# A change to a kernel

A Trainium2 kernel in Tile. Each change is traced through the code before it is run; then its result is given, and at the end why.

## The inputs

From the reference program:

~~~python
kernel_name = 'mk_conv_attn_hybrid_d2_conv_nhwc96_2d6478'
~~~

The reference program's inputs, by name, type and shape:

~~~text
x: float32 [32, 56, 56, 96]
L0_conv_Wr: float32 [96, 4]
L0_conv_br: float32 [4]
L0_conv_Wpw: float32 [4, 96, 384]
L0_conv_bpw: float32 [4, 384]
L0_conv_Wdw: float32 [4, 3, 3, 384]
L0_conv_bdw: float32 [4, 384]
L0_conv_Wpwl: float32 [4, 384, 96]
L0_conv_bpwl: float32 [4, 96]
L0_conv_g1: float32 [384]
L0_conv_b1: float32 [384]
L0_conv_m1: float32 [384]
L0_conv_v1: float32 [384]
L0_conv_g2: float32 [384]
L0_conv_b2: float32 [384]
L0_conv_m2: float32 [384]
L0_conv_v2: float32 [384]
L0_conv_g3: float32 [96]
L0_conv_b3: float32 [96]
L0_conv_m3: float32 [96]
L0_conv_v3: float32 [96]
L1_attn_w1: float32 [192, 96]
L1_attn_bn1_gamma: float32 [192]
L1_attn_bn1_beta: float32 [192]
L1_attn_bn1_mean: float32 [192]
L1_attn_bn1_var: float32 [192]
L1_attn_r: float32 [192, 192]
L1_attn_i: float32 [192, 192]
L1_attn_rb: float32 [192]
L1_attn_ib: float32 [192]
L1_attn_w2: float32 [96, 192]
L1_attn_bn2_gamma: float32 [96]
L1_attn_bn2_beta: float32 [96]
L1_attn_bn2_mean: float32 [96]
L1_attn_bn2_var: float32 [96]
L1_ffn_W1: float32 [384, 96]
L1_ffn_b1: float32 [384]
L1_ffn_W2: float32 [96, 384]
L1_ffn_b2: float32 [96]
~~~

## The kernel

This version passes the check below. Parts that the changes do not touch are left out, as marked.

~~~python
from contextlib import ExitStack
import numpy as np
import concourse.bass as bass
import concourse.tile as tile
from concourse import mybir
from concourse._compat import with_exitstack
from concourse.masks import make_identity
F32 = mybir.dt.float32
F16 = mybir.dt.float16
E5M2 = mybir.dt.float8e5
AF = mybir.ActivationFunctionType
ALU = mybir.AluOpType
AX = mybir.AxisListType
NE = 4
C = 96
M = 384
NC3 = M // 128
S = 56
N = S * S
CH = 192
K1 = S // 2 + 1
NQ = S // 2
PA = 4 * K1
SP64 = 64
KR = 2 * K1
PB = 2 * S
NS = 4
SW = S // NS
SQ = SW // 2
FWD = [(0, 8), (8, 8), (16, 8), (24, 4)]
T = SW * S
TH = T // 2
BW = 8
TB = BW * S
G = 4
WAVES = (
    (((0, 0), (0, 1), (0, 2), (0, 3)), ((1, 0), (1, 1), (1, 2), (1, 3))),
    (((0, 4), (0, 5), (0, 6), (1, 6)),),
)
ON_VECTOR = (((2, 0, 4),), ((2, 4, 3), (1, 4, 2)))
TURN = {at: q for p in WAVES for wave in p for q, at in enumerate(wave)}
NPE = 2
GK = 8
NX1 = 4
GROUPS = [(0, 16), (16, 13)]
NKIND = 3
NSTK = 9 * NC3 + 2 * NC3 + 1
NMIX = NSTK + NPE * (G - 1)
EPS_CONV = 1e-3
EPS_ATTN = 1e-5
EPS_LN = 1e-5
ROWS = {}
_at = 0
for _name, _n in [
    ("g1", M), ("v1", M), ("g3", C), ("v3", C), ("ag", CH), ("ab", CH), ("am", CH), ("av", CH),
    ("cg", C), ("cv", C), ("br", NE),
]:
    ROWS[_name] = (_at, _at + _n)
    _at += _n
NROWS = _at
VECS = {}
_at = 0
for _name, _n in [
    ("g1", 3), ("b1", 3), ("m1", 3), ("v1", 3), ("g2", 3), ("b2", 3), ("m2", 3), ("v2", 3),
    ("g3", 1), ("b3", 1), ("m3", 1), ("v3", 1), ("cg", 1), ("cb", 1), ("cm", 1), ("cv", 1),
    ("rd", 2), ("id", 2), ("rb", 2), ("ib", 2), ("fb1", 3), ("fb2", 1),
]:
    VECS[_name] = (_at, _at + _n)
    _at += _n
NVECS = _at
PE, DVE, ACT, POOL, SP = "PE", "DVE", "ACT", "POOL", "SP"
class Stream:
    def __init__(self, name, priority, gen, ready):
        self.name, self.priority, self.gen, self.ready = name, priority, gen, ready
        self.engine, self.after, self.takes = None, (), {}
    def wants(self, asked):
        if isinstance(asked, str):
            asked = (asked,)
        self.engine = asked[0]
        self.after = list(asked[1]) if len(asked) > 1 else []
        takes = asked[2] if len(asked) > 2 else ()
        if isinstance(takes, int):
            takes = ("ps",) * takes
        elif isinstance(takes, str):
            takes = (takes,)
        self.takes = {tag: takes.count(tag) for tag in takes}
class Plan:
    TAIL = {PE: 0.2, DVE: 0.12, ACT: 0.14, POOL: 0.1, SP: 0.0}
    SLACK = {PE: 0.05, DVE: 0.2, ACT: 0.1, POOL: 1.2, SP: 0.0}
    def __init__(self, **buffers):
        self.free = dict.fromkeys((PE, DVE, ACT, POOL, SP), 0.0)
        self.now = self.ready = 0.0
        self.events = {}
        self.streams = []
        self.buffers = {tag: [0.0] * n for tag, n in buffers.items()}
        self.busy = dict.fromkeys(self.free, 0.0)
        self.port = {DVE: (0.0, 0.0), POOL: (0.0, 0.0)}
        self.gap = (0.0, 0.0)
    def tick(self, engine, us, port=False):
        start = max(self.free[engine], self.ready)
        if port:
            lo, hi = self.port[POOL if engine == DVE else DVE]
            if lo <= start < hi:
                start = hi
            self.port[engine] = (start, start + us)
        self.free[engine] = start + us
        self.now = max(self.now, start + us + self.TAIL[engine])
        self.busy[engine] += us
    def done(self, *key, late=0.0):
        self.events[key] = self.now + late
    def release(self, tag="ps", at=None):
        self.buffers[tag].append(self.now if at is None else at)
        self.buffers[tag].sort()
    def release_after(self, n, used):
        used.append(self.now)
        if len(used) == n:
            self.release(at=max(used))
    def idle(self):
        (lo, hi), self.gap = self.gap, (0.0, 0.0)
        return hi - lo
    def spawn(self, name, priority, gen):
        stream = Stream(name, priority, gen, self.now)
        self.streams.append(stream)
        self._advance(stream)
    def _advance(self, stream):
        engine = stream.engine
        try:
            stream.wants(next(stream.gen))
        except StopIteration:
            self.streams.remove(stream)
        same = engine == stream.engine and engine != DVE
        stream.ready = self.free[engine] if same else self.now
    def run(self):
        while self.streams:
            best = None
            for stream in self.streams:
                if any(len(self.buffers[tag]) < n for tag, n in stream.takes.items()):
                    continue
                ready = stream.ready
                missing = False
                for key in stream.after:
                    at = self.events.get(key)
                    if at is None:
                        missing = True
                        break
                    ready = max(ready, at)
                if missing:
                    continue
                for tag, n in stream.takes.items():
                    ready = max(ready, self.buffers[tag][n - 1])
                at = max(ready, self.free[stream.engine] + self.SLACK[stream.engine])
                key = (at, stream.priority, ready)
                if best is None or key < best[0]:
                    best = key, ready, stream
            if best is None:
                raise RuntimeError(
                    "no stream can go on: "
                    + "; ".join(
                        f"{s.name} {[k for k in s.after if k not in self.events]} {s.takes}"
                        for s in self.streams
                    )
                )
            _, ready, stream = best
            has = self.free[PE]
            for tag, n in stream.takes.items():
                has = max(has, self.buffers[tag][n - 1])
                del self.buffers[tag][:n]
            self.gap = (has, ready) if stream.engine == PE else (0.0, 0.0)
            self.now = self.ready = ready
            self._advance(stream)
def _size(ap):
    return int(np.prod(ap.shape[1:]))
class Engine:
    def __init__(self, plan, engine, namespace, port=False):
        self.plan, self.engine, self.namespace, self.port = plan, engine, namespace, port
        self.loaded = []
    @property
    def behind(self):
        self.plan.ready = max(self.plan.ready, self.plan.now)
        return self
# ... lines 181 to 228 left out
):
    nc = tc.nc
    NB = x.shape[0]
    plan = None
    cp = ctx.enter_context(tc.tile_pool(name="const", bufs=1))
    psp = ctx.enter_context(tc.tile_pool(name="ps", bufs=4, space=bass.MemoryType.PSUM))
    dram = ctx.enter_context(tc.tile_pool(name="dram", bufs=2, space=bass.MemoryType.DRAM))
    def const(shape, dt, name):
        return cp.tile(shape, dt, tag=name, name=name)
    def psum(name):
        ps = psp.tile([128, 1024], F32, tag="ps", name=name)
        if plan is not None:
            for _ in range(min(40, int((plan.idle() - 0.3) / 0.19))):
                nc.tensor.matmul(ps[:PB, 0:PB], dftb_s, dftb_s, start=True, stop=True)
        return ps
    xpad = [const([C, (S + 2) * S], F32, f"x_{i}") for i in range(2)]
    xs = [xpad[b % 2][:, S : S + N] for b in range(NB)]
# ... lines 246 to 251 left out
    mixp = ctx.enter_context(tc.tile_pool(name="mix", bufs=2))
    prep = tc.tile_pool(name="prep", bufs=1)
    pp = prep.__enter__()
    row_s = pp.tile([128, NROWS], F32, tag="row_s", name="row_s")
# ... lines 256 to 272 left out
    f1 = pp.tile([C, M], F32, tag="f1", name="f1")
    nc.sync.dma_start(f1, fw1t)
    f2 = pp.tile([128, NC3, C], F32, tag="f2", name="f2")
    nc.sync.dma_start(f2, fw2t)
    w2_s = const([128, NKIND, 2, C], F32, "w2_s")
    nc.gpsimd.memset(w2_s, 0.0)
    nl_s = const([128, 4, NKIND], F32, "nl_s")
    lo = VECS["rd"][0]
    in_vecs = vecs[:, lo : lo + 8].rearrange("p (n h) -> p n h", h=2)
    for kind in range(NKIND):
        at = 128 * kind
# ... lines 284 to 299 left out
        at = SP64 * r + 8
# ... lines 301 to 303 left out
    ones = const([C, 128], F32, "ones")
# ... lines 305 to 307 left out
    def vec(name):
        lo, hi = VECS[name]
        return vec_s[:, lo:hi]
    def turned(q):
        return (slice(32 * q, 128), slice(0, 128 - 32 * q)), (slice(0, 32 * q), slice(128 - 32 * q, 128))
# ... lines 313 to 318 left out
    dc = const([128, 2, 2], F32, "dc")
    nrd = const([128, NKIND], F32, "nrd")
# ... lines 321 to 325 left out
    def row(name, p=128):
        lo, hi = ROWS[name]
        return row_s[:p, lo:hi]
    def bn_scale(to, gamma, var, eps):
        nc.vector.tensor_scalar_add(to, var, eps)
        nc.scalar.activation(to, to, AF.Sqrt)
        nc.vector.reciprocal(to, to)
        nc.vector.tensor_mul(to, to, gamma)
# ... lines 334 to 337 left out
    s1row = pp.tile([C, M], F32, tag="s1row", name="s1row")
    bn_scale(s1row, row("g1", C), row("v1", C), EPS_CONV)
    s3row = pp.tile([128, C], F32, tag="s3row", name="s3row")
    bn_scale(s3row, row("g3"), row("v3"), EPS_CONV)
    sarow = pp.tile([128, CH], F32, tag="sarow", name="sarow")
    bn_scale(sarow, row("ag"), row("av"), EPS_ATTN)
    scrow = pp.tile([128, C], F32, tag="scrow", name="scrow")
# ... lines 345 to 349 left out
    for kind in range(NKIND):
        for j in range(2):
            nc.vector.tensor_mul(w2_s[:, kind, j, :], w2_s[:, kind, j, :], scrow)
    mean_m = pp.tile([C, C], F32, tag="mean_m", name="mean_m")
    nc.gpsimd.memset(mean_m, 1.0 / C)
    center_m = pp.tile([C, C], F32, tag="center_m", name="center_m")
# ... lines 356 to 363 left out
    for h, (at, n) in enumerate(((0, 128), (128, CH - 128))):
# ... lines 365 to 383 left out
    def bn_shift(to, beta, mean, scale, tag):
        tmp = pp.tile(list(mean.shape), F32, tag=tag, name=tag)
        nc.vector.tensor_mul(tmp, mean, scale)
        nc.vector.tensor_sub(to, beta, tmp)
# ... lines 388 to 395 left out
        for to, at in turned(q):
# ... lines 397 to 400 left out
    dfta_all = pp.tile([128, NQ, PA], F32, tag="dfta_all", name="dfta_all")
# ... lines 402 to 406 left out
    for r in range(2):
        at = slice(SP64 * r, SP64 * r + SP64)
# ... lines 409 to 411 left out
        )
    dftc_s = const([PB, PB], F32, "dftc_s")
    nc.sync.dma_start(dftc_s, dftc)
    dftd_s = const([PA, NQ, PB], F32, "dftd_s")
    nc.sync.dma_start(dftd_s, dftd)
    nc.vector.tensor_copy(fw1, f1, saturate=False)
    nc.vector.tensor_copy(fw2, f2, saturate=False)
    q1 = pp.tile([128, NC3], E5M2, tag="q1", name="q1")
    nc.vector.tensor_copy(q1, vec("fb1"), saturate=False)
    nc.vector.tensor_copy(fb1, q1)
    q2 = pp.tile([128, 1], E5M2, tag="q2", name="q2")
    nc.vector.tensor_copy(q2, vec("fb2"), saturate=False)
    nc.vector.tensor_copy(fb2, q2)
    prep.__exit__(None, None, None)
    sp = ctx.enter_context(tc.tile_pool(name="strip", bufs=1))
    diag = [[const([128, 9, 32], F32, f"diag_{i}_{c}") for c in range(NPE)] for i in range(2)]
    hp = [const([128, G * BW + 2, S + 2], F32, f"hp_{c}") for c in range(NC3)]
    for t in hp:
        nc.gpsimd.memset(t, 0.0)
    g2 = const([PB, max(nk + nk % 2 for _, nk in GROUPS), CH], F32, "g2")
    nc.gpsimd.memset(g2, 0.0)
    h2 = [const([128, G * TB], F32, f"h2_{c}") for c in range(NC3)]
    def slots(ps, p, n, width, used):
        return ps[:p, 0 : n * width].rearrange("p (n w) -> p n w", w=width)[:, :, 0:used]
    def halves(ps, p, n=TH):
        return slots(ps, p, 2, 512, n)
    def as_halves(ap):
        return ap.rearrange("p (j t) -> p j t", j=2)
    plan = Plan(ps=4, mir=2, zo=1, h16=4, x1=NX1)
    V, W, A, P, Q = (
        Engine(plan, DVE, nc.vector), Engine(plan, DVE, nc.vector, True), Engine(plan, ACT, nc.scalar),
        Engine(plan, POOL, nc.gpsimd), Engine(plan, SP, nc.sync),
    )
    def mm(to, lhsT, rhs, start=True, stop=True, share=1):
        n, m = _size(to), _size(lhsT)
        if rhs.dtype == F32:
            us = 2 * max(0.00084 * n + 0.004, 0.00088 * m)
        else:
            us = 0.00042 * n + 0.004
        plan.tick(PE, us / share)
        nc.tensor.matmul(to, lhsT, rhs, start=start, stop=stop)
    def transpose(to, ap, eye):
        plan.tick(PE, 0.083)
        nc.tensor.transpose(to, ap, eye)
    def arrives(nbytes, *key):
        plan.done(*key, late=1.4 + nbytes / 220e3)
    mixed, small_of, wk2s, gds, yds, zs, x1s = {}, {}, {}, {}, {}, {}, {}
    def loads():
        for b in range(NB):
            yield SP, [(key, b - 2, s) for s in range(NS) for key in ("x read", "x1 by") if b >= 2]
            if b:
                Q.dma_start(xs[b], x[b])
            arrives(4 * C * N if b else 0, "x", b)
    def mixing():
        for b in range(NB):
            yield DVE, [("x", b)] + [("x1", b - 2, s) for s in range(NS) if b >= 2]
            pooled = mixp.tile([C, 1], F32, tag="pooled", name=f"pooled_{b}")
            V.tensor_reduce(pooled, xs[b], AX.X, ALU.add)
            pool_b = mixp.tile([C, 128], F32, tag="pool_b", name=f"pool_b_{b}")
            V.behind.tensor_scalar(pool_b, ones, pooled, 1.0 / N, ALU.mult, ALU.mult)
            rw = mixp.tile([128, NE + 1], F32, tag="rw", name=f"rw_{b}")
            yield POOL
            P.memset(rw[:, NE : NE + 1], 1.0)
            yield PE, (), 1
            ps = psum(f"ps_rw_{b}")
            mm(ps[:, 0:NE], pool_b, wr_s)
            yield DVE
            V.tensor_add(rw[:, 0:NE], ps[:, 0:NE], br_s)
            plan.release()
            yield ACT
            A.activation(rw[:, 0:NE], rw[:, 0:NE], AF.Sigmoid)
            yield DVE
            wk = mixp.tile([C, M], F32, tag="wk", name=f"wk_{b}")
            V.tensor_scalar_mul(wk, wpw_s[:, 0, :], rw[:C, 0:1])
            for e in range(1, NE):
                W.behind.scalar_tensor_tensor(wk, wpw_s[:, e, :], rw[:C, e : e + 1], wk, ALU.mult, ALU.add)
            yield DVE
            by = rw.rearrange("p (k e) -> p k e", k=1)
            prod = mixp.tile([128, NMIX, NE + 1], F32, tag="prod", name=f"prod_{b}", bufs=1)
            W.tensor_mul(prod, stk_s, by.to_broadcast([128, NMIX, NE + 1]))
            small = mixp.tile([128, NMIX], F32, tag="small", name=f"small_{b}")
            V.behind.tensor_reduce(small, prod, AX.X, ALU.add)
            mixed[b] = wk
            small_of[b] = small
            plan.done("wk", b)
            for c in range(NPE):
                plan.spawn("diagonals", 3, diagonals(b, c))
            yield DVE
            wk2 = mixp.tile([128, NC3, C], F32, tag="wk2", name=f"wk2_{b}")
            V.tensor_scalar_mul(wk2, wpwl_s[:, 0], rw[:, 0:1])
            for e in range(1, NE):
                W.behind.scalar_tensor_tensor(wk2, wpwl_s[:, e], rw[:, e : e + 1], wk2, ALU.mult, ALU.add)
            yield SP
            wk2s[b] = [wk2]
            for q in range(1, G):
                wk2q = mixp.tile([128, NPE, C], F32, tag=f"wk2_{q}", name=f"wk2_{b}_{q}")
                for to, at in turned(q):
                    Q.dma_start(wk2q[to], wk2[at, 0:NPE])
                wk2s[b].append(wk2q)
            arrives(4 * 3 * 128 * NPE * C, "wk2", b)
    def diagonals(b, c):
        yield POOL, [("dwt", b - 2, 1, 0)] * (b >= 2)
        taps = small_of[b][:, 9 * c : 9 * c + 9].rearrange("p (t k) -> p t k", k=1)
        P.tensor_mul(
            diag[b % 2][c],
            ident32.rearrange("p (k j) -> p k j", k=1).to_broadcast([128, 9, 32]),
            taps.to_broadcast([128, 9, 32]),
        )
        plan.done("diag", b, c)
    def parts_of_all():
        for b in range(NB):
            for p in range(2):
                yield b, p, ((b, 0) if p else (b - 1, 1)) if (b, p) != (0, 0) else None
    def readers(b, p, c):
        on_pe = [("dwt", b, p, i) for i, w in enumerate(WAVES[p]) if c in [at[0] for at in w]]
        return on_pe + [("dwv", b, p, c)] * (c in [at[0] for at in ON_VECTOR[p]])
    def expansion():
        for b, p, before in parts_of_all():
            xb = xpad[b % 2]
            for c in (2, 0, 1):
                for part, (at, ns) in enumerate((((0, (9, 9)), (18, (8, 8))), ((0, (8, 8)), (16, (9,))))[p]):
                    yield PE, [("wk", b)] + (readers(*before, c) if before else []), 1
                    wk = mixed[b]
                    ps = psum(f"ps_pw_{b}_{p}_{c}_{part}")
                    for j, n in enumerate(ns):
                        lo = (G * BW * p + at + j * n) * S
                        mm(
                            ps[:, 512 * j : 512 * j + n * S],
                            wk[:, 128 * c : 128 * c + 128],
                            xb[:, lo : lo + n * S],
                        )
                    plan.spawn("evac pw", 3, expanded(b, p, c, part, at, ns, ps))
            plan.done("exp", b, p)
# ... lines 545 to 558 left out
    def convolved_tensor():
        for b, p, before in parts_of_all():
            for i, wave in enumerate(WAVES[p]):
                needs = [("prj", *before)] if before else []
                for c in {c for c, _ in wave}:
                    needs += [("hp", b, p, c, 0), ("hp", b, p, c, 1), ("diag", b, c)]
                yield PE, needs, 2
                ps = [psum(f"ps_dw_{b}_{p}_{i}_{u}") for u in range(2)]
                for t in range(9):
                    w, h = divmod(t, 3)
                    for q, (c, k) in enumerate(wave):
                        for g in range(G):
                            at = slice(32 * g, 32 * g + 32)
                            to = 32 * ((g + q) % G)
                            bank = 512 * (q % 2)
                            lo = BW * (k % G) + w
                            mm(
                                ps[q // 2][to : to + 32, bank : bank + TB],
                                diag[b % 2][c][at, t, :],
                                hp[c][at, lo : lo + BW, h : h + S],
                                start=(t == 0),
                                stop=(t == 8),
                                share=12.7,
                            )
                plan.tick(PE, 0.4)
                plan.done("dwt", b, p, i)
                plan.spawn("evac dw", 6, convolved(b, p, i, wave, ps))
    def convolved(b, p, i, wave, ps):
        for q, (c, k) in enumerate(wave):
            yield ACT
            at = NSTK + NPE * (q - 1) + c if q else 10 * NC3 + c
            A.activation(
                h2[c][:, TB * (k % G) : TB * (k % G) + TB],
                ps[q // 2][:, 512 * (q % 2) : 512 * (q % 2) + TB],
                AF.Relu,
                bias=small_of[b][:, at : at + 1],
            )
            if q % 2:
                plan.release()
        plan.done("h2t", b, p, i)
    def convolved_vector():
        for b, p, before in parts_of_all():
            for c, k0, nk in ON_VECTOR[p]:
                at = k0 % G
                to = h2[c][:, TB * at : TB * (at + nk)]
                to3 = to.rearrange("p (w h) -> p w h", h=S)
                needs = [("hp", b, p, c, 0), ("hp", b, p, c, 1)]
                if before:
                    needs.append(("prj", *before))
                for t in range(9):
                    yield (ACT if t == 0 else DVE), needs
                    small = small_of[b]
                    w, h = divmod(t, 3)
                    seen = hp[c][:, BW * at + w : BW * (at + nk) + w, h : h + S]
                    weight = small[:, 9 * c + t : 9 * c + t + 1]
                    if t == 0:
                        A.activation(to3, seen, AF.Copy, scale=weight)
                    else:
                        W.scalar_tensor_tensor(to3, seen, weight, to3, ALU.mult, ALU.add)
                plan.done("dwv", b, p, c)
                yield ACT
                k = 10 * NC3 + c
                A.activation(to, to, AF.Relu, bias=small[:, k : k + 1])
                plan.done("h2v", b, p, c)
    def projection():
        for b, p, _ in parts_of_all():
            needs = [("h2t", b, p, i) for i in range(len(WAVES[p]))] + [("wk2", b)]
            needs += [("h2v", b, p, c) for c, *_ in ON_VECTOR[p]]
            for s, blocks in (((0, (0, 1)), (1, (2, 3))), ((2, (4, 5)), (3, (6,))))[p]:
                yield PE, needs + [("exp", b, 1)] * (s == 1), 1
                ps = psum(f"ps_pwl_{b}_{s}")
                for c in range(NC3):
                    for j, k in enumerate(blocks):
                        at = TB * (k % G)
                        mm(
                            ps[:C, 512 * j : 512 * j + TB],
                            wk2s[b][TURN.get((c, k), 0)][:, c, :],
                            h2[c][:, at : at + TB],
                            start=(c == 0),
                            stop=(c == NC3 - 1),
                        )
                plan.spawn("evac prj", 6, projected(b, s, blocks, ps))
            plan.done("prj", b, p)
    def projected(b, s, blocks, ps):
# ... lines 643 to 652 left out
        if b not in x1s:
            x1s[b] = dram.tile([C, N], F32, tag="x1", name=f"x1_{b}", bufs=3)
        at = slice(blocks[0] * TB, (blocks[-1] + 1) * TB)
        Q.dma_start(x1s[b][:, at], xs[b][:, at])
        arrives(4 * C * n * TB, "x1 by", b, s)
    def moments(name, xt, lo, n, who, out, kept=None):
        ps = psum(f"ps_t_{name}")
# ... lines 660 to 662 left out
        seen = slots(ps, PB, n, 128, C)
# ... lines 664 to 669 left out
        st = sp.tile([PB, 8, 6], F32, tag=f"st_{who}", name=f"st_{name}")[:, 0:n]
        for q in range(n):
            V.bn_stats(st[:, q, :], seen[:, q, :])
        dm = sp.tile([PB, 2, 8], F32, tag=f"dm_{who}", name=f"dm_{name}")[:, :, 0:n]
# ... lines 674 to 685 left out
        rstd = sp.tile([np_, 8], F32, tag=f"rstd_{who}", name=f"rstd_{name}")[:, 0:n]
        A.activation(rstd, v, AF.Sqrt, bias=eps_ln[:np_], scale=1.0 / C)
# ... lines 688 to 692 left out
    def forward(parity):
        for b in range(NB):
            for s in range(parity, NS, 2):
                yield PE, [("x1", b, s)] + [("g2 read", b - 2)] * (b >= 2), 1
                if b not in gds:
                    gds[b] = dram.tile([2, SP64, NQ, CH], F32, tag="gd", name=f"gd_{b}")
# ... lines 699 to 702 left out
                for q0 in range(0, n, 4):
# ... lines 704 to 717 left out
                    ha = sp.tile([128, 4, CH], F32, tag=f"ha{parity}", name=f"ha_{b}_{s}_{q0}")
# ... lines 719 to 730 left out
                    for q in range(0, 4, 2):
                        for odd in range(2):
                            for r in range(2):
# ... lines 734 to 736 left out
                                mm(
                                    ps[SP64 * c : SP64 * c + SP64, to : to + CH],
                                    dfta_s[at, lo + q0 + q + odd, :],
                                    ha[at, q + odd, :],
# ... lines 741 to 743 left out
                    g = sp.tile([128, 4, CH], F32, tag=f"g{parity}", name=f"g_{b}_{s}_{q0}")
                    A.copy(
                        g.rearrange("p (j o) m -> p o j m", o=2),
                        ps.rearrange("p (o j w) -> p o j w", o=2, j=2)[:, :, :, 0:CH],
                    )
                    plan.release()
                    yield SP
                    at = lo + q0
                    for c in range(2):
                        Q.dma_start(gd[c, :, at : at + 4, :], g[SP64 * c : SP64 * c + SP64])
                arrives(8 * SP64 * 4 * CH, "g", b, s)
    def frequency_loads():
        n = 0
        for b in range(NB):
            for i, (k0, nk) in enumerate(GROUPS):
                yield SP, [("g", b, s) for s in range(NS)] + [("g2", n - 1)] * (n >= 1)
                for c in range(2):
                    Q.dma_start(
                        g2[S * c : S * c + S, 0:nk, :],
                        gds[b][c, 2 * k0 : 2 * (k0 + nk)].rearrange("(k i) q m -> (i q) k m", i=2),
                    )
                arrives(4 * PB * nk * CH, "g2 here", n)
                n += 1
            plan.done("g2 read", b)
    def frequencies():
        n = 0
        flat = g2.rearrange("p k m -> p (k m)")
        for b in range(NB):
            for i, (k0, nk) in enumerate(GROUPS):
                for kind in range(NKIND):
                    yield PE, [("g2 here", n)] + [("z read", n - 1)] * (n >= 1), 1
                    ps = psum(f"ps_b_{b}_{k0}_{kind}")
                    size = (nk + (kind < 2)) // 2
                    for j in range(size):
                        at = 2 * CH * j + 128 * kind
                        mm(ps[:, 128 * j : 128 * j + PB], flat[:, at : at + 128], dftb_s)
                    plan.spawn("nonlinearity", 4, nonlinearity(n, b, k0, size, kind, ps))
                plan.done("g2", n)
                plan.spawn("spectrum", 4, spectrum(n, b, i, k0, nk))
                n += 1
    def nonlinearity(n, b, k0, nk, kind, ps):
        rd, idg, rb, ib = (nl_s[:, j, kind : kind + 1] for j in range(4))
        nr = nrd[:, kind : kind + 1]
        re = slots(ps, 128, nk, 128, S)
        im = ps[:, 0 : nk * 128].rearrange("p (n w) -> p n w", w=128)[:, :, S:PB]
        yield ACT
        zt = sp.tile([128, GK, PB], F32, tag=f"z_{kind}", name=f"z_{b}_{k0}_{kind}")
        zs[n, kind] = zt
        zr, zi = zt[:, 0:nk, 0:S], zt[:, 0:nk, S:PB]
        A.activation(zi, re, AF.Identity, scale=idg, bias=ib)
        first = k0 == 0 and kind < 2
        if first:
            A.activation(zr, re, AF.Identity, scale=rd, bias=rb)
            yield DVE
            n0 = CH - 128 if kind else 128
            at0 = zt[:n0, 0, 0 : S + 1 : S]
            V.tensor_add(at0, at0, dc[:n0, kind, :])
        yield ACT, (), "mir"
        used = []
        m = sp.tile([128, GK, PB], F32, tag="mir", name=f"mir_{b}_{k0}_{kind}", bufs=2)
        mr, mi = m[:, 0:nk, 0:S], m[:, 0:nk, S:PB]
        plan.spawn("imaginary parts", 0, imaginary_parts(n, kind, im, zi, mi, rd, nr, used))
        if not first:
            A.activation(zr, re, AF.Identity, scale=rd, bias=rb)
        A.activation(mr, im, AF.Abs, scale=idg)
        plan.release_after(2, used)
        yield POOL
        P.tensor_add(mr, mr, zr)
        yield ACT, [("im", n, kind)]
        A.activation(m[:, 0:nk, :], m[:, 0:nk, :], AF.Relu)
        yield DVE
        W.scalar_tensor_tensor(zr, zr, 2.0, mr, ALU.mult, ALU.max)
        W.scalar_tensor_tensor(zi, zi, 0.0, mi, ALU.max, ALU.subtract)
        plan.release("mir")
        plan.done("z", n, kind)
    def imaginary_parts(n, kind, im, zi, mi, rd, nr, used):
        yield DVE
        V.scalar_tensor_tensor(mi, im, nr, zi, ALU.mult, ALU.add)
        V.behind.scalar_tensor_tensor(zi, im, rd, zi, ALU.mult, ALU.add)
        plan.release_after(2, used)
        plan.done("im", n, kind)
    def spectrum(n, b, i, k0, nk):
        for at in range(0, nk, GK):
            some = min(GK, nk - at)
            needs = [("z", n, kind) for kind in range(NKIND)] + [("y", n - 1)] * (n >= 1)
            yield PE, needs + [("yt read", b - 2, s) for s in range(NS) if b >= 2], 1
            if b not in yds:
                yds[b] = dram.tile([PA, NQ, C], F32, tag="yd", name=f"yd_{b}")
            ps = psum(f"ps_w2_{b}_{k0}_{at}")
            for k in range(0, some, 2):
                w, j = min(2, some - k), (at + k) // 2
                to = slots(ps, PB, GK, 128, C)[:, k : k + w, :]
                used = 128 if w == 2 else CH - 128
                mm(to, zs[n, 1][:used, j, :], w2_s[:used, 1, 0:w, :], stop=False)
                for u in range(w):
                    mm(to[:, u, :], zs[n, 2 * u][:, j, :], w2_s[:, 2 * u, u, :], start=False, stop=u == w - 1)
            if at + some == nk:
                plan.done("z read", n)
            yield ACT, (), "zo"
            zo = sp.tile([PB, GK, C], F32, tag="zo", name=f"zo_{b}_{k0}_{at}")
            A.copy(zo[:, 0:some, :], slots(ps, PB, some, 128, C))
            plan.release()
            yield PE, (), 1
            ps = psum(f"ps_c_{b}_{k0}_{at}")
            for a in range(0, some, 4):
                e = min(a + 4, some)
                mm(
                    ps[:PB, 128 * a : 128 * e].rearrange("p (n w) -> p n w", w=128)[:, :, 0:C],
                    dftc_s,
                    zo[:, a:e, :],
                )
            yield DVE
            V.tensor_copy(zo[:, 0:some, :], slots(ps, PB, some, 128, C))
            plan.release()
            if at + some == nk:
                plan.done("y", n)
            yield SP
            k = k0 + at
            Q.dma_start(
                yds[b][4 * k : 4 * (k + some)].rearrange("(k a) q m -> (a q) k m", a=4), zo[:, 0:some, :]
            )
            plan.release("zo", plan.now + 2.6)
        arrives(4 * PB * GK * C, "yd", b, i)
    def inverse(parity):
        for b in range(NB):
            for s in range(parity, NS, 2):
                yield SP, [("yd", b, i) for i in range(len(GROUPS))] + [("x1 by", b, s) for s in range(NS)], "x1"
                strip = sp.tile([C, T], F32, tag="x1", name=f"x1_{b}_{s}", bufs=NX1)
                Q.dma_start(strip, x1s[b][:, s * T : s * T + T])
                yt = sp.tile([PA, SQ, C], F32, tag=f"yt{parity}", name=f"yt_{b}_{s}")
                q0 = s * SQ
                Q.dma_start(yt[0:PB], yds[b][0:PB, q0 : q0 + SQ, :])
                Q.dma_start(yt[PB:PA], yds[b][PB:PA, q0 : q0 + SQ, :])
                arrives(4 * PA * SQ * C + 4 * C * T, "yt", b, s)
                plan.done("yt read", b, s)
                yield PE, [("yt", b, s)], 1
                ps = psum(f"ps_d_{b}_{s}")
                for q in range(SQ):
                    mm(ps[:C, 128 * q : 128 * q + PB], yt[:, q, :], dftd_s[:, s * SQ + q, :])
                yield DVE
                strip3 = strip.rearrange("p (q t) -> p q t", t=PB)
                V.scalar_tensor_tensor(
                    strip3, slots(ps, C, SQ, 128, PB), cb[:C], strip3, ALU.add, ALU.add
                )
                plan.release()
# ... lines 889 to 893 left out
                nm = sp.tile([PB, SQ], F32, tag=f"nm{parity}", name=f"nm_{b}_{s}")
# ... lines 895 to 897 left out
                nt8 = sp.tile([PB, SQ, C], E5M2, tag=f"nt8{parity}", name=f"nt8_{b}_{s}")
                for q in range(SQ):
# ... lines 900 to 902 left out
                    )
                yield PE, (), 1
                ps = psum(f"ps_n_{b}_{s}")
                for q in range(SQ):
                    mm(ps[:C, 128 * q : 128 * q + PB], nt8[:, q, :], ident8)
                yield ACT
                n = sp.tile([C, T], E5M2, tag=f"n8{parity}", name=f"n8_{b}_{s}")
                A.activation(
                    n.rearrange("p (q t) -> p q t", t=PB), slots(ps, C, SQ, 128, PB), AF.Copy,
                    saturate=False,
                )
                plan.release()
                h8 = {}
                for c in range(NC3):
                    yield PE, (), 1
                    ps = psum(f"ps_f1_{b}_{s}_{c}")
                    for j in range(2):
                        mm(
                            ps[:, 512 * j : 512 * j + TH],
                            fw1[:, 128 * c : 128 * c + 128],
                            n[:, j * TH : j * TH + TH],
                        )
                    plan.spawn("hidden", 2, hidden(parity, b, s, c, ps, h8))
                yield PE, [("h8", b, s, c) for c in range(NC3)], 1
                ps = psum(f"ps_f2_{b}_{s}")
                for c in range(NC3):
                    for j in range(2):
                        mm(
                            ps[:C, 512 * j : 512 * j + TH],
                            fw2[:, c, :],
                            h8[c][:, j * TH : j * TH + TH],
                            start=(c == 0),
                            stop=(c == NC3 - 1),
                        )
                yield ACT, (), "h16"
                y16 = sp.tile([128, T], F16, tag="h16", name=f"y16_{b}_{s}", bufs=4)[:C]
                A.copy(as_halves(y16), halves(ps, C))
                plan.release()
                yield DVE
                V.tensor_scalar(y16, y16, fb2[:C], None, ALU.add)
                yield POOL
                P.tensor_add(strip, strip, y16)
                plan.release("h16")
                yield SP
                Q.dma_start(out[b, :, s * T : s * T + T], strip)
                plan.release("x1", plan.now + 3.0)
    def hidden(parity, b, s, c, ps, h8):
        yield ACT, (), "h16"
        h16 = sp.tile([128, T], F16, tag="h16", name=f"h16_{b}_{s}_{c}", bufs=4)
        A.copy(as_halves(h16), halves(ps, 128))
        plan.release()
        yield DVE
        V.tensor_scalar(h16, h16, fb1[:, c : c + 1], 0.0, ALU.add, ALU.max)
        yield POOL
        h = sp.tile([128, T], E5M2, tag=f"h8{parity}_{c}", name=f"h8_{b}_{s}_{c}")
        P.tensor_copy(h, h16, saturate=False)
        plan.release("h16")
        h8[c] = h
        plan.done("h8", b, s, c)
    with tc.manual_schedule():
        for name, priority, stream in (
            ("loads", 8, loads()), ("mixing", 6, mixing()), ("inverse", 1, inverse(0)),
            ("inverse", 0, inverse(1)), ("frequency loads", 0, frequency_loads()),
            ("frequencies", 1, frequencies()), ("forward", 0, forward(0)),
            ("forward", 0, forward(1)), ("projection", 7, projection()),
            ("vector", 5, convolved_vector()), ("tensor", 2, convolved_tensor()),
            ("expansion", 7, expansion()),
        ):
            plan.spawn(name, priority, stream)
        plan.run()
def _dft_constants():
    i = np.arange(S)
    k1 = np.arange(K1)
    a = np.zeros((2, S, NQ, K1, 2, 2))
    d = np.zeros((K1, 2, 2, NQ, 2, S))
    weight = np.where((k1 == 0) | (k1 == S // 2), 0.5, 1.0)
    for w in range(S):
# ... lines 980 to 985 left out
    angle = 2 * np.pi * np.outer(i, i) / S
    cos = np.cos(angle).reshape(NQ, 2, S)
    sin = np.sin(angle).reshape(NQ, 2, S)
    bm = np.zeros((2, 2, NQ, 2, S))
    cm = np.zeros((2, S, 2, 2, NQ))
    for p in range(2):
# ... lines 992 to 1003 left out
def _lay_out(i):
    def chunks(v):
        v = np.asarray(v)
        return np.moveaxis(v.reshape((NC3, 128) + v.shape[1:]), 0, 1)
    def padded(v):
        o = np.zeros((128, 1), np.float32)
        o[:C, 0] = v
        return o
    def two(v):
        o = np.zeros((128, 2), np.float32)
        o[:C] = np.asarray(v).reshape(2, C).T
        return o
    i = {k: np.asarray(v) for k, v in i.items()}
    L, A, F = "L0_conv_", "L1_attn_", "L1_ffn_"
# ... lines 1018 to 1053 left out
def kernel(**inputs):
# ... lines 1055 to 1059 left out
    args = [
        nc.dram_tensor(k, v.shape, mybir.dt.from_np(v.dtype), kind="ExternalInput").ap()
        for k, v in arrays.items()
    ]
    args.append(nc.dram_tensor("out_0_dram", (nb, C, N), F32, kind="ExternalOutput").ap())
# ... lines 1065 to 1070 left out
~~~

## The check

Each version is built for the chip and then run in the instruction-level simulator with its race detector on. The run must end, and the outputs must be finite and agree with the reference within bounds. A version can fail by a data race, a semaphore race, a deadlock, NaN or inf, wrong values, a read of memory that it has not written, or a refusal by the build. The simulator fills memory that was never written with NaN and refuses most reads of bytes that still belong to an earlier tile. Tile gives a tile its slot at its first write; tiles of one tag take their slots in the order in which the code first writes them, while other ready work may be reordered; a deadlock over slots is found when the kernel is built.

## Change 1, to the kernel above

~~~diff
--- before.py
+++ after.py
@@ -40,9 +40,10 @@
 ON_VECTOR = (((2, 0, 4),), ((2, 4, 3), (1, 4, 2)))
 TURN = {at: q for p in WAVES for wave in p for q, at in enumerate(wave)}
 NPE = 2
-GK = 8
+GK = 10
+KB = 5
 NX1 = 4
-GROUPS = [(0, 16), (16, 13)]
+GROUPS = [(0, 10), (10, 10), (20, 9)]
 NKIND = 3
 NSTK = 9 * NC3 + 2 * NC3 + 1
 NMIX = NSTK + NPE * (G - 1)
@@ -86,7 +87,7 @@
         self.takes = {tag: takes.count(tag) for tag in takes}
 class Plan:
     TAIL = {PE: 0.2, DVE: 0.12, ACT: 0.14, POOL: 0.1, SP: 0.0}
-    SLACK = {PE: 0.05, DVE: 0.2, ACT: 0.1, POOL: 1.2, SP: 0.0}
+    SLACK = {PE: 0.0, DVE: 0.0, ACT: 0.0, POOL: 0.0, SP: 0.0}
     def __init__(self, **buffers):
         self.free = dict.fromkeys((PE, DVE, ACT, POOL, SP), 0.0)
         self.now = self.ready = 0.0
@@ -111,10 +112,10 @@
     def release(self, tag="ps", at=None):
         self.buffers[tag].append(self.now if at is None else at)
         self.buffers[tag].sort()
-    def release_after(self, n, used):
+    def release_after(self, n, used, tag="ps"):
         used.append(self.now)
         if len(used) == n:
-            self.release(at=max(used))
+            self.release(tag, max(used))
     def idle(self):
         (lo, hi), self.gap = self.gap, (0.0, 0.0)
         return hi - lo
@@ -428,8 +429,9 @@
     hp = [const([128, G * BW + 2, S + 2], F32, f"hp_{c}") for c in range(NC3)]
     for t in hp:
         nc.gpsimd.memset(t, 0.0)
-    g2 = const([PB, max(nk + nk % 2 for _, nk in GROUPS), CH], F32, "g2")
-    nc.gpsimd.memset(g2, 0.0)
+    g2s = [const([PB, GK, CH], F32, f"g2_{i}") for i in range(2)]
+    for t in g2s:
+        nc.gpsimd.memset(t, 0.0)
     h2 = [const([128, G * TB], F32, f"h2_{c}") for c in range(NC3)]
     def slots(ps, p, n, width, used):
         return ps[:p, 0 : n * width].rearrange("p (n w) -> p n w", w=width)[:, :, 0:used]
@@ -437,7 +439,7 @@
         return slots(ps, p, 2, 512, n)
     def as_halves(ap):
         return ap.rearrange("p (j t) -> p j t", j=2)
-    plan = Plan(ps=4, mir=2, zo=1, h16=4, x1=NX1)
+    plan = Plan(ps=4, nl=2, zo=1, h16=4, x1=NX1)
     V, W, A, P, Q = (
         Engine(plan, DVE, nc.vector), Engine(plan, DVE, nc.vector, True), Engine(plan, ACT, nc.scalar),
         Engine(plan, POOL, nc.gpsimd), Engine(plan, SP, nc.sync),
@@ -464,11 +466,12 @@
             arrives(4 * C * N if b else 0, "x", b)
     def mixing():
         for b in range(NB):
-            yield DVE, [("x", b)] + [("x1", b - 2, s) for s in range(NS) if b >= 2]
+            yield ACT, [("x", b)] + [("x1", b - 2, s) for s in range(NS) if b >= 2]
             pooled = mixp.tile([C, 1], F32, tag="pooled", name=f"pooled_{b}")
-            V.tensor_reduce(pooled, xs[b], AX.X, ALU.add)
-            pool_b = mixp.tile([C, 128], F32, tag="pool_b", name=f"pool_b_{b}")
-            V.behind.tensor_scalar(pool_b, ones, pooled, 1.0 / N, ALU.mult, ALU.mult)
+            A.activation(xs[b], xs[b], AF.Copy, accum_out=pooled)
+            yield DVE
+            pool_b = mixp.tile([C, 128], F32, tag="pool_b", name=f"pool_b_{b}", bufs=1)
+            V.tensor_scalar(pool_b, ones, pooled, 1.0 / N, ALU.mult, ALU.mult)
             rw = mixp.tile([128, NE + 1], F32, tag="rw", name=f"rw_{b}")
             yield POOL
             P.memset(rw[:, NE : NE + 1], 1.0)
@@ -495,7 +498,7 @@
             small_of[b] = small
             plan.done("wk", b)
             for c in range(NPE):
-                plan.spawn("diagonals", 3, diagonals(b, c))
+                plan.spawn("diagonals", 5, diagonals(b, c))
             yield DVE
             wk2 = mixp.tile([128, NC3, C], F32, tag="wk2", name=f"wk2_{b}")
             V.tensor_scalar_mul(wk2, wpwl_s[:, 0], rw[:, 0:1])
@@ -582,7 +585,7 @@
                             )
                 plan.tick(PE, 0.4)
                 plan.done("dwt", b, p, i)
-                plan.spawn("evac dw", 6, convolved(b, p, i, wave, ps))
+                plan.spawn("evac dw", 0, convolved(b, p, i, wave, ps))
     def convolved(b, p, i, wave, ps):
         for q, (c, k) in enumerate(wave):
             yield ACT
@@ -756,113 +759,137 @@
         n = 0
         for b in range(NB):
             for i, (k0, nk) in enumerate(GROUPS):
-                yield SP, [("g", b, s) for s in range(NS)] + [("g2", n - 1)] * (n >= 1)
+                yield SP, [("g", b, s) for s in range(NS)] + [("g2", n - 2)] * (n >= 2)
                 for c in range(2):
                     Q.dma_start(
-                        g2[S * c : S * c + S, 0:nk, :],
+                        g2s[n % 2][S * c : S * c + S, 0:nk, :],
                         gds[b][c, 2 * k0 : 2 * (k0 + nk)].rearrange("(k i) q m -> (i q) k m", i=2),
                     )
-                arrives(4 * PB * nk * CH, "g2 here", n)
+                arrives(5 * PB * nk * CH, "g2 here", n)
                 n += 1
             plan.done("g2 read", b)
     def frequencies():
         n = 0
-        flat = g2.rearrange("p k m -> p (k m)")
         for b in range(NB):
             for i, (k0, nk) in enumerate(GROUPS):
+                flat = g2s[n % 2].rearrange("p k m -> p (k m)")
                 for kind in range(NKIND):
-                    yield PE, [("g2 here", n)] + [("z read", n - 1)] * (n >= 1), 1
+                    yield PE, [("g2 here", n)] + [("z read", n - 1)] * (n >= 1 and kind == 2), 1
                     ps = psum(f"ps_b_{b}_{k0}_{kind}")
                     size = (nk + (kind < 2)) // 2
                     for j in range(size):
                         at = 2 * CH * j + 128 * kind
                         mm(ps[:, 128 * j : 128 * j + PB], flat[:, at : at + 128], dftb_s)
-                    plan.spawn("nonlinearity", 4, nonlinearity(n, b, k0, size, kind, ps))
+                    plan.spawn("nonlinearity", 3, nonlinearity(n, b, k0, size, kind, ps))
                 plan.done("g2", n)
                 plan.spawn("spectrum", 4, spectrum(n, b, i, k0, nk))
                 n += 1
     def nonlinearity(n, b, k0, nk, kind, ps):
         rd, idg, rb, ib = (nl_s[:, j, kind : kind + 1] for j in range(4))
-        nr = nrd[:, kind : kind + 1]
         re = slots(ps, 128, nk, 128, S)
         im = ps[:, 0 : nk * 128].rearrange("p (n w) -> p n w", w=128)[:, :, S:PB]
-        yield ACT
-        zt = sp.tile([128, GK, PB], F32, tag=f"z_{kind}", name=f"z_{b}_{k0}_{kind}")
-        zs[n, kind] = zt
-        zr, zi = zt[:, 0:nk, 0:S], zt[:, 0:nk, S:PB]
-        A.activation(zi, re, AF.Identity, scale=idg, bias=ib)
-        first = k0 == 0 and kind < 2
-        if first:
-            A.activation(zr, re, AF.Identity, scale=rd, bias=rb)
+        yield ACT, (), "nl"
+        u, w, mr, mi = (
+            sp.tile([128, GK // 2, S], F32, tag=f"nl{j}", name=f"nl{j}_{b}_{k0}_{kind}", bufs=2)[:, 0:nk]
+            for j in range(4)
+        )
+        used, over = [], []
+        A.activation(w, re, AF.Identity, scale=idg, bias=ib)
+        imaginary = imaginary_parts(n, b, k0, nk, kind, im, w, mi, used, over)
+        if k0 == 0 and kind < 2:
+            A.activation(u, re, AF.Identity, scale=rd, bias=rb)
             yield DVE
             n0 = CH - 128 if kind else 128
-            at0 = zt[:n0, 0, 0 : S + 1 : S]
-            V.tensor_add(at0, at0, dc[:n0, kind, :])
-        yield ACT, (), "mir"
-        used = []
-        m = sp.tile([128, GK, PB], F32, tag="mir", name=f"mir_{b}_{k0}_{kind}", bufs=2)
-        mr, mi = m[:, 0:nk, 0:S], m[:, 0:nk, S:PB]
-        plan.spawn("imaginary parts", 0, imaginary_parts(n, kind, im, zi, mi, rd, nr, used))
-        if not first:
-            A.activation(zr, re, AF.Identity, scale=rd, bias=rb)
+            V.tensor_add(u[:n0, 0, 0:1], u[:n0, 0, 0:1], dc[:n0, kind, 0:1])
+            V.tensor_add(w[:n0, 0, 0:1], w[:n0, 0, 0:1], dc[:n0, kind, 1:2])
+            yield ACT
+            plan.spawn("imaginary parts", 0, imaginary)
+        else:
+            plan.spawn("imaginary parts", 0, imaginary)
+            A.activation(u, re, AF.Identity, scale=rd, bias=rb)
         A.activation(mr, im, AF.Abs, scale=idg)
         plan.release_after(2, used)
         yield POOL
-        P.tensor_add(mr, mr, zr)
-        yield ACT, [("im", n, kind)]
-        A.activation(m[:, 0:nk, :], m[:, 0:nk, :], AF.Relu)
+        P.tensor_add(mr, mr, u)
+        yield ACT
+        A.activation(mr, mr, AF.Relu)
+        yield DVE, [("z read", n - 1)] * (n >= 1)
+        zr = spectrum_of(n, b, k0, kind)[:, 0:nk, 0:S]
+        W.scalar_tensor_tensor(zr, u, 2.0, mr, ALU.mult, ALU.max)
+        plan.release_after(2, over, "nl")
+        plan.done("z", n, kind, 0)
+    def imaginary_parts(n, b, k0, nk, kind, im, w, mi, used, over):
         yield DVE
-        W.scalar_tensor_tensor(zr, zr, 2.0, mr, ALU.mult, ALU.max)
-        W.scalar_tensor_tensor(zi, zi, 0.0, mi, ALU.max, ALU.subtract)
-        plan.release("mir")
-        plan.done("z", n, kind)
-    def imaginary_parts(n, kind, im, zi, mi, rd, nr, used):
+        V.scalar_tensor_tensor(mi, im, nrd[:, kind : kind + 1], w, ALU.mult, ALU.add)
+        V.behind.scalar_tensor_tensor(w, im, nl_s[:, 0, kind : kind + 1], w, ALU.mult, ALU.add)
+        plan.release_after(2, used)
+        yield ACT
+        A.activation(mi, mi, AF.Relu)
+        yield DVE, [("z read", n - 1)] * (n >= 1)
+        zi = spectrum_of(n, b, k0, kind)[:, 0:nk, S:PB]
+        W.scalar_tensor_tensor(zi, w, 0.0, mi, ALU.max, ALU.subtract)
+        plan.release_after(2, over, "nl")
+        plan.done("z", n, kind, 1)
+    def spectrum_of(n, b, k0, kind):
+        if (n, kind) not in zs:
+            zs[n, kind] = sp.tile([128, GK // 2, PB], F32, tag=f"z_{kind}", name=f"z_{b}_{k0}_{kind}")
+        return zs[n, kind]
+    def spectrum(n, b, i, k0, nk):
+        needs = [("z", n, kind, j) for kind in range(NKIND) for j in range(2)]
+        needs += [("y", n - 1)] * (n >= 1)
+        yield PE, needs + [("yt read", b - 2, s) for s in range(NS) if b >= 2], 1
+        if b not in yds:
+            yds[b] = dram.tile([PA, NQ, C], F32, tag="yd", name=f"yd_{b}")
+        ps = psum(f"ps_w2_{b}_{k0}")
+        def place(k, w=1):
+            at = 512 * (k // KB) + C * (k % KB)
+            return ps[:PB, at : at + C * w]
+        low = CH - 128
+        for k in range(0, nk, 2):
+            w, j = min(2, nk - k), k // 2
+            mixed_z = zs[n, 1][:, j, :]
+            if w == 2 and k % KB < KB - 1:
+                mm(place(k, 2), mixed_z, w2_s[:, 1].rearrange("p u c -> p (u c)"), stop=False)
+                for u in range(2):
+                    mm(place(k + u), zs[n, 2 * u][:, j, :], w2_s[:, 2 * u, u, :], start=False, stop=u == 1)
+            else:
+                for u in range(w):
+                    at = slice(low * u, low * u + low)
+                    mm(place(k + u), mixed_z[at], w2_s[at, 1, u, :], stop=False)
+                    mm(place(k + u), zs[n, 2 * u][:, j, :], w2_s[:, 2 * u, u, :], start=False)
+        plan.done("z read", n)
+        def banks(ap):
+            full = nk // KB
+            yield (
+                ap[:, 0 : full * KB, :].rearrange("p (j k) c -> p j (k c)", j=full),
+                slots(ps, PB, full, 512, KB * C),
+            )
+            if nk % KB:
+                n = C * (nk % KB)
+                yield ap[:, full * KB : nk, :].rearrange("p k c -> p (k c)"), ps[:PB, 512 * full : 512 * full + n]
+        yield ACT, (), "zo"
+        zo = sp.tile([PB, GK, C], F32, tag="zo", name=f"zo_{b}_{k0}")
+        for to, seen in banks(zo):
+            A.copy(to, seen)
+        plan.release()
+        yield PE, (), 1
+        ps = psum(f"ps_c_{b}_{k0}")
+        for at in range(0, nk, KB):
+            e = min(at + KB, nk)
+            mm(
+                ps[:PB, 512 * (at // KB) : 512 * (at // KB) + C * (e - at)], dftc_s,
+                zo[:, at:e, :].rearrange("p k c -> p (k c)"),
+            )
         yield DVE
-        V.scalar_tensor_tensor(mi, im, nr, zi, ALU.mult, ALU.add)
-        V.behind.scalar_tensor_tensor(zi, im, rd, zi, ALU.mult, ALU.add)
-        plan.release_after(2, used)
-        plan.done("im", n, kind)
-    def spectrum(n, b, i, k0, nk):
-        for at in range(0, nk, GK):
-            some = min(GK, nk - at)
-            needs = [("z", n, kind) for kind in range(NKIND)] + [("y", n - 1)] * (n >= 1)
-            yield PE, needs + [("yt read", b - 2, s) for s in range(NS) if b >= 2], 1
-            if b not in yds:
-                yds[b] = dram.tile([PA, NQ, C], F32, tag="yd", name=f"yd_{b}")
-            ps = psum(f"ps_w2_{b}_{k0}_{at}")
-            for k in range(0, some, 2):
-                w, j = min(2, some - k), (at + k) // 2
-                to = slots(ps, PB, GK, 128, C)[:, k : k + w, :]
-                used = 128 if w == 2 else CH - 128
-                mm(to, zs[n, 1][:used, j, :], w2_s[:used, 1, 0:w, :], stop=False)
-                for u in range(w):
-                    mm(to[:, u, :], zs[n, 2 * u][:, j, :], w2_s[:, 2 * u, u, :], start=False, stop=u == w - 1)
-            if at + some == nk:
-                plan.done("z read", n)
-            yield ACT, (), "zo"
-            zo = sp.tile([PB, GK, C], F32, tag="zo", name=f"zo_{b}_{k0}_{at}")
-            A.copy(zo[:, 0:some, :], slots(ps, PB, some, 128, C))
-            plan.release()
-            yield PE, (), 1
-            ps = psum(f"ps_c_{b}_{k0}_{at}")
-            for a in range(0, some, 4):
-                e = min(a + 4, some)
-                mm(
-                    ps[:PB, 128 * a : 128 * e].rearrange("p (n w) -> p n w", w=128)[:, :, 0:C],
-                    dftc_s,
-                    zo[:, a:e, :],
-                )
-            yield DVE
-            V.tensor_copy(zo[:, 0:some, :], slots(ps, PB, some, 128, C))
-            plan.release()
-            if at + some == nk:
-                plan.done("y", n)
-            yield SP
-            k = k0 + at
-            Q.dma_start(
-                yds[b][4 * k : 4 * (k + some)].rearrange("(k a) q m -> (a q) k m", a=4), zo[:, 0:some, :]
-            )
-            plan.release("zo", plan.now + 2.6)
+        for to, seen in banks(zo):
+            V.tensor_copy(to, seen)
+        plan.release()
+        plan.done("y", n)
+        yield SP
+        Q.dma_start(
+            yds[b][4 * k0 : 4 * (k0 + nk)].rearrange("(k a) q m -> (a q) k m", a=4), zo[:, 0:nk, :]
+        )
+        plan.release("zo", plan.now + 2.6)
         arrives(4 * PB * GK * C, "yd", b, i)
     def inverse(parity):
         for b in range(NB):
@@ -922,7 +949,7 @@
                             fw1[:, 128 * c : 128 * c + 128],
                             n[:, j * TH : j * TH + TH],
                         )
-                    plan.spawn("hidden", 2, hidden(parity, b, s, c, ps, h8))
+                    plan.spawn("hidden", 1, hidden(parity, b, s, c, ps, h8))
                 yield PE, [("h8", b, s, c) for c in range(NC3)], 1
                 ps = psum(f"ps_f2_{b}_{s}")
                 for c in range(NC3):
@@ -961,12 +988,12 @@
         plan.done("h8", b, s, c)
     with tc.manual_schedule():
         for name, priority, stream in (
-            ("loads", 8, loads()), ("mixing", 6, mixing()), ("inverse", 1, inverse(0)),
-            ("inverse", 0, inverse(1)), ("frequency loads", 0, frequency_loads()),
-            ("frequencies", 1, frequencies()), ("forward", 0, forward(0)),
-            ("forward", 0, forward(1)), ("projection", 7, projection()),
-            ("vector", 5, convolved_vector()), ("tensor", 2, convolved_tensor()),
-            ("expansion", 7, expansion()),
+            ("loads", 6, loads()), ("mixing", 5, mixing()), ("inverse", 3, inverse(0)),
+            ("inverse", 0, inverse(1)), ("frequency loads", 1, frequency_loads()),
+            ("frequencies", 0, frequencies()), ("forward", 0, forward(0)),
+            ("forward", 2, forward(1)), ("projection", 7, projection()),
+            ("vector", 6, convolved_vector()), ("tensor", 5, convolved_tensor()),
+            ("expansion", 5, expansion()),
         ):
             plan.spawn(name, priority, stream)
         plan.run()
~~~

### Trace

1. The hunks, in order.
- Constants: `GK` 8 to 10, new `KB = 5`, `GROUPS` becomes (0,10), (10,10), (20,9).
- `SLACK` all zero; `release_after` takes a tag. Both touch the emission order and, through `plan.idle()`, the number of filler matmuls in `psum`.
- `g2` becomes two tiles `g2s`, each [112, 10, 192], memset to zero.
- Plan buffer `mir=2` becomes `nl=2`.
- `mixing`: the pooled sum moves to ScalarE, an in-place Copy of `xs[b]` with `accum_out=pooled`; `pool_b` gets `bufs=1`.
- Priorities of "diagonals" and "evac dw".
- `frequency_loads`: writes `g2s[n % 2]`, needs `("g2", n - 2)`.
- `frequencies`: `flat` per group; `("z read", n - 1)` only for kind 2.
- `nonlinearity`, `imaginary_parts`: new tags `nl0` to `nl3` (bufs 2); `z_{kind}` shrinks to 5 slots, made by `spectrum_of`.
- `spectrum`: one PSUM tile per group, outputs packed by `place`, five per bank; a new branch that slices partitions by `low = 64`.
- Priorities of "hidden" and the main streams.

2. Pooling on ScalarE. `xs[b]` is [96, 3136] fp32 in SBUF, read and written at the same addresses by a Copy; `pooled` receives the sum along the free dimension before `V.tensor_scalar` reads it. Both accesses are tile accesses that Tile tracks. Whether the accumulator starts from zero depends on the builder; the Trainium skill does not say. The body of `Engine.__getattr__` is left out. The rewrite leaves the values of `xs[b]` unchanged, and expansion readers come after `("wk", b)`, later in the same stream.

3. `g2s` and `flat`. Loads write `0:nk` of 10 slots. `flat` has 1920 columns. For nk = 10: size 5 for all kinds; last read is j = 4, kind 2: at = 384·4 + 256 = 1792, end 1920, in bounds. For nk = 9: kinds 0 and 1 have size 5, kind 2 size 4. Kind 1, j = 4 reads 1664 to 1792; slot 8 ends at 1728, so 64 columns come from slot 9, which holds the memset zeros or an earlier group's data, finite either way. They become partitions 64 to 127 of `zs[n, 1][:, 4]`. For k = 8, w = 1, the else branch reads only `mixed_z[0:64]`, so the stale half never reaches the output. The load of n is emitted after `("g2", n - 2)`, which follows the last matmul that reads the same tile.

4. `ps_b` banks. Outputs at 128·j, width 112, j up to 4: bank 0 for j = 0 to 3, bank 1 for j = 4. Each is a single matmul with start and stop, none crosses column 512.

5. The arithmetic of `nonlinearity`. `w` plays the old `zi`, `u` the old `zr`. `dc[..., 0:1]` goes to `u` and `dc[..., 1:2]` to `w`, matching the old stride-S pair (columns 0 and S). In the first-group branch the adds come before the spawn, so `mi` sees the corrected `w`. The final writes cover `0:nk` × `0:S` and `0:nk` × `S:PB` on 128 partitions; `spectrum` reads j below size for each kind (kind 2 only with u = 1, j up to 3 when nk = 9). No unwritten byte is read.

6. Slots. Is a `z_{kind}` tile (bufs 1) first written while the former one still has unissued readers? Both first writes sit behind `yield DVE, [("z read", n - 1)]`, which follows all matmuls on `zs[n - 1]`. Is there a cycle through `nl`? Groups n kinds 0 and 1 can hold both `nl` sets until `z read` n−1; that needs all `z` of n−1. Kind 2 of n−1 takes its PSUM tile before kinds 0 and 1 of n on the same stream, and its `nl` request at priority 3 has the earlier ready time, while kind 0 of n can only take `nl` after its own matmuls. If kinds 0 and 1 of n took both sets first, the plan would raise "no stream can go on". With equal `at` and priority the key picks the smaller `ready`, and `at` of the earlier stream is never larger; the earlier one wins. The "ps" count: kind 2 of n is held back until `z read`, so until then at most two PSUM tiles of n sit waiting on `nl`, and those free once n−1 finishes its `z`, which needs no further PSUM.

7. `place` by hand, nk = 10. k = 0: columns 0 to 192, bank 0, combined branch. k = 2: 192 to 384. k = 4: k % 5 = 4, else branch: place(4) = 384 to 480 in bank 0, place(5) = 512 to 608 in bank 1. k = 6: 608 to 800; k = 8: 800 to 992. Each group starts, accumulates and stops before the next start in its bank, so a start clears bits only of finished groups. In the combined branch the start writes 192 columns and both follow-ups add within them.

8. Row tiles in the else branch. `mm(place(k + u), mixed_z[at], w2_s[at, 1, u, :], stop=False)` has K = 64 and M = 112. For u = 0 operands start at partition 0; for u = 1 at partition 64, both `lhsT` and `rhs`, which the Trainium skill, "TensorE: Matmul & The Clock Gate", allows: the row position follows the operands' start at 0/32/64/96. The Trainium skill, "PSUM — Partial Sum Buffer", states that writes from different row tiles of one tiling mode into one bank and quadrant collide. The two 64-row matmuls at k = 4 go to different banks: rows 0–63 to bank 0, rows 64–127 to bank 1. That pair is clear.

9. Neighbours in bank 1. After the rows 64–127 matmul into place(5) comes `mm(place(5), zs[n, 2][:, j, :], ..., start=False)`, K = 128 from partition 0, same bank, same columns, accumulating. Does it count as another row tile? It spans the whole array, rows 64–127 included, so it occupies the row groups of its predecessor and is not a disjoint tile of the 64-row mode; the collision rule speaks of tiles of one mode. The same holds in bank 0 for rows 0–63 followed by the full matmul. For nk = 9, k = 8 puts a rows 0–63 matmul into bank 1 (800 to 896); the rows 64–127 matmul into bank 1 lies four full-array matmuls earlier (the follow-up at place(5) and three for k = 6), and that page's engine section gives matmuls start and completion in program order. A race detector that compares only row-tile start positions could still flag row 64 against row 0 in bank 1; the printed lines do not settle that.

10. Values of the else branch. u = 1 contracts only partitions 64–127 of kind 1, where the combined form uses all 128 against `w2_s[:, 1, u]`. The combined form is right only if `w2_s[0:64, 1, 1]` is zero, since those partitions belong to the even frequency; the memset gives the zeros and the filling lines are left out. The slice then loses nothing.

11. `banks`. nk = 10: full = 2, [112, 2, 480] on both sides. nk = 9: full = 1, then 4·96 = 384 columns from 512 to 896, exactly place(5) to place(8). `ps_c` matmuls are 480 or 384 wide, one bank each. The store covers rows 4·k0 to 116 = PA at the last group.

12. Space per partition. `g2`: 12288 to 15360 bytes (+3072). `z`: 10752 to 6720 (−4032). `mir` 7168 to `nl` 8 × 1120 = 8960 (+1792). `zo` +768, `pool_b` −512. Net about +1.1 KiB; the total cannot be formed.

13. Weighing. No printed line gives a certain fault. The riskiest new access is the rows 64–127 matmul into bank 1 beside full-array writes to that bank; `place` closes the collision between the two half tiles by sending k = 4 and k = 5 to different banks. Lesser risks are the new emission order and the accumulator start. The forecast is a pass, with a PSUM bank conflict as the likeliest failure.

Verdict before the run: it passes the check (chance of passing: 62 in 100).

### Result

The version failed with a data race.

~~~text
PsumBankConflict: PSUM bank conflict (core 0): PE WRITE(ps_w2_0_20_2301) and the earlier PE WRITE(ps_w2_0_20_2301) both use PSUM bank 3, partitions 0-31, and nothing orders them: the earlier instruction is PE instruction #1354 and engine PE is only synchronized with PE instructions through #1201. PSUM collision: two Tensor Engine matmuls from different row tiles (stationary operands at SBUF partitions 64 and 0, tiling mode 64x128) write the same PSUM bank quadrant (partitions 0-111 and 0-111) without ordering. The PE array runs different row tiles of one tiling mode concurrently; on trn2 this is NRT error 1004 (PSUM_COLLISION) at 4 or more fp32 columns per matmul and silently wrong sums at 1-2 columns.
Prior Instruction I-2310 :  PE Matmult out=[dt.float32@ps_w2_0_20_2301_set+512:[[1024, 112], [1, 96]]] in=[dt.float32@w2_s_103_set+37152:[[576, 64], [1, 96]], dt.float32@z_0_20_1_2124_set+36064:[[560, 64], [1, 112]]] start_tensor_calc=True stop_tensor_calc=False tile_size=(64, 128) tile_position=(64, 0) 
Current Instruction I-2315 :  PE Matmult out=[dt.float32@ps_w2_0_20_2301_set+800:[[1024, 112], [1, 96]]] in=[dt.float32@w2_s_103_set+192:[[576, 64], [1, 96]], dt.float32@z_0_20_1_2124_set+448:[[560, 64], [1, 112]]] start_tensor_calc=True stop_tensor_calc=False tile_size=(64, 128) tile_position=(0, 0) 
~~~

## Trying a fix

The message pairs two writes of `ps_w2_0_20_2301`: prior I-2310 at column +512, `place(5)`, position (64, 0), and current I-2315 at +800, `place(8)`, position (0, 0). For nk = 9, k = 4 with u = 1 contracts partitions 64-127; k = 8 with w = 1 contracts 0-63 into the same bank. Step 9 saw the pair but relied on program order; the detector does not count the four full-array matmuls between as ordering the two row tiles. The change's `mixed_z[at]` line set this off. All writes of a bank need one row position. Contracting all 128 partitions in both uses of the branch supplies it, without moving outputs. The combined form already needs zeros in the other frequency's half of `w2_s`, and both halves of `mixed_z` are written.

~~~diff
--- before.py
+++ after.py
@@ -845,5 +845,4 @@
             at = 512 * (k // KB) + C * (k % KB)
             return ps[:PB, at : at + C * w]
-        low = CH - 128
         for k in range(0, nk, 2):
             w, j = min(2, nk - k), k // 2
@@ -855,6 +854,5 @@
             else:
                 for u in range(w):
-                    at = slice(low * u, low * u + low)
-                    mm(place(k + u), mixed_z[at], w2_s[at, 1, u, :], stop=False)
+                    mm(place(k + u), mixed_z, w2_s[:, 1, u, :], stop=False)
                     mm(place(k + u), zs[n, 2 * u][:, j, :], w2_s[:, 2 * u, u, :], start=False)
         plan.done("z read", n)
~~~

Every matmul of `spectrum` into `ps_w2` now starts at partition 0 with 128 rows, so no two row tiles meet. For k = 8 the extra 64 partitions hold finite values and meet zero weights. `mm` charges by output and stationary columns, so emission order, slots and space stay as they were. The risk left is a later fault hidden behind the stop at group 20, such as wrong values or another race; a pass is more likely. Chance of passing: 84 in 100.

The patched version passed the check.

The run confirms that whole-partition operands end the conflict and that values stay within bounds; the patched version was not run on a chip. It cures the fault, giving up the half-array contraction. "All writes of a bank need one row position" is too strong: a wait between the two half-tile writes would also do. "128 rows" misses the filler matmuls of `psum`, which contract the 112 partitions of `dftb_s`. The zero weights rest on left-out lines.

## Why change 1 failed

The deciding rule comes from the message: two row tiles of one tiling mode may not write one bank quadrant on queue order alone. The Trainium skill, "PSUM — Partial Sum Buffer", leaves that ordering to software. Before the change, `spectrum` sliced only `[:used]` from partition 0, so it had no second row tile.

On the chip, by the message, such writes at 96 columns per matmul raise error 1004 when they run concurrently.

The trace in hindsight. Step 9 found the pair and closed it wrongly: "the rows 64–127 matmul into bank 1 lies four full-array matmuls earlier", followed by an appeal to "start and completion in program order". The count of four is right. The step assumed that order and distance separate the writes. Starting and completing in order does not exclude overlap, and the PSUM page, already cited in step 8, leaves synchronization between row tiles to software. No printed line puts a wait between these two matmuls.

The remark that "the printed lines do not settle that" is true of the detector, whose code is not printed. That the pair falls under the rule in the message was settled by what step 9 had already listed: same bank, same mode, different row tiles.

Step 13 built on that error. `place` does separate the two half tiles of k = 4 and k = 5 in every group, but for nk = 9 the half tile of k = 8 shares bank 1 with the one of `place(5)`. So "No printed line gives a certain fault" is false. The step also named the full-array neighbours as the risk, while the reported pair is the two half tiles. The patched version, which keeps those neighbours and drops the half tiles, passed.

To carry over. When a change slices matmul operands to start at different partitions, list for every group size, the odd tail included, which row tiles write each PSUM bank. Two row tiles of one mode that write one bank quadrant need a wait or an explicit drain between them; otherwise give them separate banks or quadrants, or one row position, as the patch does. Queue order and matmuls in between are not to be counted as that wait.
